# A change to a kernel

A Trainium2 kernel in raw Bass. Each change is traced through the code before it is run; then its result is given, and at the end why.

## The inputs

From the reference program:

~~~python
kernel_name = 'mk_seq_postln_d1_jaxref_r4_38ffe3'
~~~

The reference program's inputs, by name, type and shape:

~~~text
L0_attn_x: float32 [8, 1024, 256]
L0_attn_qkv_w: float32 [768, 256]
L0_attn_proj_w: float32 [256, 256]
L0_attn_proj_b: float32 [256]
L0_attn_curvature: float32 [1, 4, 1, 1]
L0_ffn_scores: float32 [1024, 8]
L0_ffn_expert_weights: float32 [1024, 2]
L0_ffn_expert_indices: int32 [1024, 2]
L0_ffn_w1: float32 [8, 256, 1024]
L0_ffn_w2: float32 [8, 1024, 256]
L0_ffn_bias: float32 [256]
~~~

## The kernel

This version passes the check below. Parts that the changes do not touch are left out, as marked.

~~~python
from contextlib import ExitStack
import numpy as np
import concourse.bass as bass
from concourse import mybir
F32 = mybir.dt.float32
BF16 = mybir.dt.bfloat16
I32 = mybir.dt.int32
ALU = mybir.AluOpType
ACT = mybir.ActivationFunctionType
AX = mybir.AxisListType
P = 128
B, T, C = 8, 1024, 256
H, HD = 16, 16
N_DOT, N_HYP = 6, 4
N_COS = H - N_DOT - N_HYP
HYP0, COS0 = N_DOT, N_DOT + N_HYP
NT = T // P
CK = C // P
HB = 512
GW = P // HD
QPART = (0, 0, 1, 0, 2, 1)
KPART = (0, 1, 0, 2, 0, 1)
NPAIR = len(QPART)
KR = NPAIR * HD
NE, TOPK, FF = 8, 2, 1024
N_TOK = 1024
NROW = N_TOK * TOPK
NTILE = NROW // P + NE - 1
NCOL = NT * TOPK
TINY = 1e-24
# ... lines 31 to 39 stand in the diff
        self.sem = ctx.enter_context(nc.semaphore(name))
        self.per, self.step, self.carried = per, step, carried
    def start(self, engine):
        assert self.carried
        engine.sem_inc(self.sem, self.per * self.step)
    def at(self, turn, k=0):
        return turn * (self.per * self.step) + (k + 1 + self.per * self.carried) * self.step
    def before(self, turn, k=0):
        assert self.carried
        return turn * (self.per * self.step) + (k + 1) * self.step
# ... lines 50 to 56 stand in the diff
        def sem(name):
            return ctx.enter_context(nc.semaphore(name))
        def ev(name, per=1, step=1):
            return Event(ctx, nc, name, per, step)
# ... lines 61 to 77 stand in the diff
        parts = sb("p_parts", [P, 4, 3, T], BF16)
        rest = sb("p_rest", [P, 4, T])
        vt = sb("p_vt", [P, 4, NT, 4, VW])
        ra = sb("p_ra", [P, NR])
        rr = sb("p_rr", [P, NR])
        rt = sb("p_rt", [P, NR])
        trest = sb("p_trest", [NR, P])
# ... lines 85 to 102 stand in the diff
        v_ready, v_copied, v_sent = ev("p_v_ready", 4), ev("p_v_copied", 4), ev("p_v_sent", 1, 16)
        mul_done, rot_ready = ev("p_mul_done", 8), ev("p_rot_ready", 4)
# ... lines 105 to 113 stand in the diff
        @block.sync
        def _(sp):
            def load_x(b):
                if b >= 2:
                    sp.wait_ge(v_ready.sem, v_ready.at(b - 2, 3))
                sp.dma_start(xT[:, b % 2], io["xt"][b].rearrange("(c p) t -> p c t", p=P)).then_inc(x_here[b % 2].sem, 16)
# ... lines 120 to 129 stand in the diff
            def store_roots(b):
# ... lines 131 to 147 stand in the diff
                if b:
                    store_roots(b - 1)
                store_values(b)
                if b:
                    store_parts(b - 1, 2)
# ... lines 153 to 174 stand in the diff
                    if k == 3 and t and b:
                        pe.wait_ge(t_rest.sem, t_rest.at(b - 1))
                    for c in range(CK):
# ... lines 178 to 239 left out
        def _(act):
            act.preload_act_table_set("natural_log_exp_and_others")
            def square(b, k):
                act.wait_ge(qk_ready.sem, qk_ready.at(b, k))
                if b:
                    if k < 2:
                        act.wait_ge(rows_ready.sem, rows_ready.at(b - 1))
                    else:
                        act.wait_ge(norm_ready.sem, norm_ready.at(b - 1))
                act.activation(sq[:, k, :], slot[k][:], ACT.Square).then_inc(sq_ready.sem, 1)
# ... lines 250 to 258 left out
            def high(b, k):
                if k < 2:
                    act.wait_ge(rot_ready.sem, rot_ready.at(b, k))
# ... lines 262 to 268 stand in the diff
                act.activation(parts[:, k, 1, :], rest[:, k, :], ACT.Copy).then_inc(mid_ready.sem, 1)
            def copy_row_sums(b):
                act.wait_ge(rows_ready.sem, rows_ready.at(b))
                if b:
# ... lines 273 to 279 stand in the diff
            def inverse_norms(b):
# ... lines 281 to 284 left out
            def high_roots(b):
                act.wait_ge(t_turned.sem, t_turned.at(b))
                if b:
                    act.wait_ge(tp_sent.sem, tp_sent.at(b - 1))
                act.activation(tp[:, 0, :], slot[3][0:NR, HB:HB + P], ACT.Copy).then_inc(t_hi.sem, 1)
# ... lines 290 to 310 stand in the diff
                copy_values(b, 3)
# ... lines 312 to 314 left out
                copy_row_sums(b)
# ... lines 316 to 321 stand in the diff
            high(B - 1, 3)
            middle_roots(B - 1)
            middle(B - 1, 2)
            middle(B - 1, 3)
        @block.vector
        def _(dve):
# ... lines 328 to 336 stand in the diff
            dve.wait_ge(list_step, 4)
            dve.tensor_tensor_scan(cnt[:, 2].rearrange("p e n -> p (e n)"), lists[:, 3, :],
                                   cnt[:, 1].rearrange("p e n -> p (e n)"), 0.0, ALU.mult, ALU.add).then_inc(list_step, 1)
            dve.wait_ge(list_step, 5)
            dve.tensor_tensor(cnt[:, 1], cnt[:, 2], cnt[:, 1], ALU.subtract).then_inc(list_step, 1)
            dve.wait_ge(list_step, 6)
            dve.tensor_tensor(cnt[:, 0], cnt[:, 0], cnt[:, 1], ALU.add).then_inc(list_step, 1)
            dve.wait_ge(list_step, 7)
            dve.tensor_tensor(cnt[:, 1], cnt[:, 2, :, NCOL - 1:NCOL].to_broadcast([P, NE, NCOL]), grid[:, 4], ALU.is_gt) \
                .then_inc(list_step, 1)
            dve.wait_ge(list_step, 8)
            dve.tensor_reduce(per[:, 0], cnt[:, 1], AX.X, ALU.add).then_inc(list_step, 1)
            dve.memset(per[:, 3], 1.0).then_inc(list_step, 1)
            dve.wait_ge(list_step, 10)
# ... lines 351 to 392 stand in the diff
                if b:
                    dve.wait_ge(lo_ready.sem, lo_ready.at(b - 1, k))
                dve.tensor_tensor(rest[:, k, :], rot[:, k, :], parts[:, k, 0, :], ALU.subtract).then_inc(rest_ready.sem, 1)
# ... lines 396 to 405 left out
            def rest_of_roots(b):
# ... lines 407 to 409 left out
                dve.tensor_tensor(trest[:], slot[3][0:NR, HB:HB + P], tp[:, 0, :], ALU.subtract).then_inc(t_rest.sem, 1)
            def low_roots(b):
                dve.wait_ge(t_mid.sem, t_mid.at(b))
                dve.tensor_tensor(tp[:, 2, :], trest[:], tp[:, 1, :], ALU.subtract).then_inc(t_lo.sem, 1)
# ... lines 414 to 444 stand in the diff
                leave_rest(b, 0)
# ... lines 446 to 451 left out
            low_roots(B - 1)
        @block.gpsimd
        def _(pool):
# ... lines 455 to 472 stand in the diff
                    pool.wait_ge(rt_step.sem, rt_step.at(b, k))
                pool.wait_ge(r_exp.sem, r_exp.at(b))
# ... lines 475 to 484 left out
            for b in range(B):
# ... lines 486 to 490 left out
                low(b, 0)
# ... lines 492 to 498 stand in the diff
        def ev(name, per=1, step=1, carried=False):
            return Event(ctx, nc, name, per, step, carried)
        def sem(name):
            return ctx.enter_context(nc.semaphore(name))
# ... lines 503 to 519 left out
        NU, QH, GK = 8, 32, 64
# ... lines 521 to 588 left out
        for r, (_, _, first_step, steps) in enumerate(ROUNDS):
# ... lines 590 to 598 left out
        for n, at in SUMS.items():
# ... lines 600 to 605 left out
        for at, item in ((25, ("shift",)), (104, ("variance", 0)), (106, ("inverse_root", 0)),
                         (112, ("newton", 0)), (114, ("normalize", 0, 0)), (115, ("normalize", 0, 1)), (116, ("mid_out",)),
                         (121, ("add_bias",)), (123, ("statistics", 1, 0, NT // 2)), (124, ("statistics", 1, NT // 2, NT)),
                         (125, ("variance", 1)), (126, ("inverse_root", 1)), (129, ("newton", 1)),
                         (131, ("normalize", 1, 0)), (132, ("normalize", 1, 1)), (133, ("rows_out",)), (141, ("rows_in",))):
# ... lines 611 to 632 left out
        def last_turn(n, part=1):
# ... lines 634 to 642 left out
        ident = sb("a_ident", [P, P])
        identb = sb("a_identb", [P, P], BF16)
        masks = sb("a_masks", [P, 2, P])
        masksb = sb("a_masksb", [P, 2, P], BF16)
        hmasks = sb("a_hmasks", [P, 2, 2, GK])
        hmaskb = sb("a_hmaskb", [P, 2, GK], BF16)
        curv = sb("a_curv", [P, 1])
        root = sb("a_root", [P, 5])
# ... lines 651 to 658 stand in the diff
        M_ROWS = 4 * NT
        mneg = sb("a_mneg", [P, N_DOT * NT])
# ... lines 661 to 667 left out
        X = sb("a_X", [P, NT, C])
# ... lines 669 to 674 left out
        first = sb("a_first", [P, C])
        sB = [ctx.enter_context(nc.psum_tensor(f"a_s{i}", [P, 2, HB], F32)) for i in range(2)]
        oB = psum("a_o")
        wB = [psum(f"a_w{i}") for i in range(WB)]
# ... lines 679 to 687 stand in the diff
        x_here, x_ready = ev("a_x_here", 1, 16), ev("a_x_ready")
        score = ev("a_score", NQ * 2, carried=True)
        prob = ev("a_prob", NQ * 2, carried=True)
# ... lines 691 to 705 left out
        mid_sent, out_sent = ev("a_mid_sent", 1, 16), ev("a_out_sent", 1, 16)
        first_here, spread_out = sem("a_first_here"), sem("a_spread_out")
        cleared, rows_clear = sem("a_cleared"), sem("a_rows_clear")
# ... lines 709 to 751 stand in the diff
                    c0, c1 = columns_of(r)
                    sp.wait_ge(m_step.sem, m_step.at(b, 5 * r + 4))
                    sp.dma_start(m_parts[c0:c1], mpart[0:c1 - c0, r]).then_inc(m_sent.sem, 16)
                    sp.wait_ge(m_sent.sem, m_sent.at(b, r))
                    for h in hs:
# ... lines 757 to 768 stand in the diff
                pe.wait_ge(prob.sem, prob.at(b, x - 2) if x >= 2 else prob.before(b, 2 * NQ - 2 + x))
# ... lines 770 to 892 left out
            def turn(b, first=False):
                for u, step in enumerate(work):
                    for k, slot in enumerate(step):
                        if u < NQ:
                            if k == 0 and u == 0:
                                pe.wait_ge(qk_here[0].sem, qk_here[0].at(b))
                            if k == 0 and u in (12, 24):
                                here = m_here[u // 24]
                                pe.wait_ge(here.sem, here.at(b))
                            if k % 2 == 0:
                                scores(b, u, k // 2)
                        for item in slot:
                            if not is_late(item):
                                do(b, b, item, wide)
                            elif not first:
                                do(b, b - 1, item, wide)
                            elif item[0] in RINGED:
                                wide_bank(b, wide[item])
                                pe.wait_ge(wide_full.sem, wide_full.at(b, wide[item] - 1) if wide[item] else
# ... lines 912 to 917 stand in the diff
                do(B, B - 1, item, tail_wide)
        @block.scalar
        def _(act):
# ... lines 921 to 923 left out
            act.wait_ge(consts, 16 * NCONST)
# ... lines 925 to 931 stand in the diff
                act.wait_ge(valued.sem, valued.at(b, u - 2) if u >= 2 else valued.before(b, NQ - 2 + u))
                act.wait_ge(score.sem, score.at(b, x))
                act.activation(PT[:, u % 2, 2 * k:2 * k + 2, 0:w], sB[x % 2][:, :, 0:w], ACT.Exp,
                               scale=scale_of(GROUPS[g][2 * k])).then_inc(prob.sem, 1)
# ... lines 936 to 968 left out
            def turn(b, first=False):
                for u, step in enumerate(work):
                    for k, slot in enumerate(step):
                        if u < NQ and k % 2 == 0:
                            exponentials(b, u, k // 2)
                        for item in slot:
                            if not is_late(item):
                                do(b, item)
                            elif not first:
                                do(b - 1, item)
# ... lines 979 to 984 left out
        def _(pool):
# ... lines 986 to 988 left out
            def rows_in(b):
                pool.dma_start(X[:], io["x"][bass.ds(b, 1)].rearrange("o (n p) c -> p (o n) c", p=P)) \
                    .then_inc(x_here.sem, 16)
# ... lines 992 to 1017 left out
                    def step(k, ins):
                        ins.then_inc(rs_step.sem, 1)
                        pool.wait_ge(rs_step.sem, rs_step.at(d, 4 * n + k))
# ... lines 1021 to 1050 left out
            def turn(b, is_first=False, is_last=False):
                for u, step in enumerate(work):
                    if is_first and u == 16:
                        clear_rows()
                    for slot in step:
                        for item in slot:
# ... lines 1057 to 1063 stand in the diff
                                do(b, b - 1, item)
                    if is_last and u % 4 == 1 and u // 4 < NT:
                        load_rows(u // 4)
# ... lines 1067 to 1074 stand in the diff
            for item in tail:
                do(B, B - 1, item)
            pool.wait_ge(spread_out, 16 * NCOL)
            pool.wait_ge(mid_sent.sem, mid_sent.at(B - 1))
            pool.wait_ge(out_sent.sem, out_sent.at(B - 1))
        @block.vector
# ... lines 1081 to 1104 stand in the diff
                x = wide["argument", n, k, pc]
# ... lines 1106 to 1202 left out
                        dve.wait_ge(wide_free.sem, wide_free.at(b, index["project", n1 - 1]))
# ... lines 1204 to 1243 left out
            def turn(b, first=False):
                for step in work:
                    for slot in step:
                        for item in slot:
                            if not is_late(item):
                                do(b, b, item, wide)
                            elif not first:
                                do(b, b - 1, item, wide)
                            elif item[0] in RINGED:
                                dve.wait_ge(wide_full.sem, wide_full.at(b, wide[item]))
                                dve.wait_ge(wide_free.sem, wide_free.at(b, wide[item] - 1) if wide[item] else
# ... lines 1255 to 1260 stand in the diff
                do(B, B - 1, item, tail_wide)
def experts(nc, io, x_mid, route):
    with ExitStack() as ctx:
        def sb(name, shape, dt=F32):
            return ctx.enter_context(nc.sbuf_tensor(name, shape, dt))
        def sem(name):
            return ctx.enter_context(nc.semaphore(name))
# ... lines 1268 to 1272 left out
        ident = sb("e_ident", [P, P])
        bias = sb("e_bias", [P, C])
# ... lines 1275 to 1277 left out
        rows = sb("e_rows", [P, NTILE, C])
# ... lines 1279 to 1299 left out
        block = ctx.enter_context(nc.Block())
# ... lines 1301 to 1400 left out
        def _(dve):
# ... lines 1402 to 1438 left out
            def normalize(a):
                n0, n1 = a * NT // HALVES, (a + 1) * NT // HALVES
                dve.wait_ge(root_ready, 2 * a + 2)
                def step(k, ins):
                    ins.then_inc(ln_chain, 1)
                    dve.wait_ge(ln_chain, 4 * a + k)
# ... lines 1445 to 1449 left out
                for n in range(n0, n1):
                    ins = dve.tensor_scalar(acc[:, n, :], acc[:, n, :], mv[:, n, 0:1], rs[:, 1, n:n + 1],
                                            ALU.subtract, ALU.mult)
                ins.then_inc(normed, 1)
            for a in range(HALVES):
# ... lines 1455 to 1478 stand in the diff
    hmasks = np.stack([np.where(ahead, 1e9, 0.0), ~ahead], 1).astype(np.float32)
    lists = np.zeros((P, 5, NE, NCOL), np.float32)
    lists[:, 0] = (first < second).astype(np.float32).reshape(P, NE, NCOL)
# ... lines 1482 to 1485 left out
    tile_no = np.ascontiguousarray(np.broadcast_to(np.arange(NTILE, dtype=np.float32)[None, :, None], (P, NTILE, NE)))
    return {
        "lists": lists.reshape(P, 5, P),
        "tile_no": tile_no,
# ... lines 1490 to 1497 stand in the diff
def lay_out(L0_attn_x, L0_attn_qkv_w, L0_attn_curvature, L0_attn_proj_w, L0_attn_proj_b, L0_ffn_bias,
# ... lines 1499 to 1514 stand in the diff
    rcurv[:, 2, N_HYP:] = 1.0
# ... lines 1516 to 1531 left out
def build(nc, io):
    def scratch(name, shape, dt=F32):
        return nc.dram_tensor(name, shape, dt, kind="Internal").ap()
    qk_parts = scratch("qk_parts", [B, 2, 3, C, T], BF16)
    t_parts = scratch("t_parts", [B, 3, 2 * N_HYP, T], BF16)
    v_rows = scratch("v_rows", [B, P, 4 * NT * 4 * VW])
    m_parts = scratch("m_parts", [N_DOT * NT, 3, P], BF16)
    x_mid = scratch("x_mid", [B, T, C])
    with ExitStack() as ctx:
# ... lines 1541 to 1548 stand in the diff
    from concourse.bass_utils import run_bass_kernel_spmd
    nc = bacc.Bacc("TRN2", target_bir_lowering=False, num_devices=1)
    arrays = {f"in_{n}": np.asarray(a) for n, a in {**shape_constants(), **lay_out(**inputs)}.items()}
    io = {n[3:]: nc.dram_tensor(n, a.shape, mybir.dt.from_np(a.dtype), kind="ExternalInput").ap()
# ... lines 1553 to 1556 left out
~~~

## The check

Each version is built for the chip and then run in the instruction-level simulator with its race detector on. The run must end, and the outputs must be finite and agree with the reference within bounds. A version can fail by a data race, a semaphore race, a deadlock, NaN or inf, wrong values, a read of memory that it has not written, or a refusal by the build. The simulator fills memory that was never written with NaN and refuses most reads of bytes that still belong to an earlier tile. The race detector takes semaphore waits and drains, with what follows from them, as order. Queue order serves between TensorE's matmuls and transposes, except in the row-tile case below; on another engine it does not order a compute instruction's write after an earlier compute instruction's read, whatever the distance. It also counts as data races, when nothing orders them, two engines on one PSUM bank and 32-partition quadrant, reads included; two matmuls from different row tiles of one tiling mode into one bank and quadrant; and two Pool instructions in which different Q7 cores both read or both write the same 16 partitions, the cores being counted from each operand's start partition. A wait on an engine's compute instruction covers its earlier compute instructions. Most reads of SBUF or PSUM bytes last written under another tensor's name are refused, padding included.

## Change 1, to the kernel above

~~~diff
--- before.py
+++ after.py
@@ -31,9 +31,9 @@
 HYP_GROUP = tuple(range(HYP0, COS0))
 GROUPS = ((12, 13, 14, 15), (10, 11, 4, 5), (0, 1, 2, 3), HYP_GROUP)
 PACKED = tuple(h for g in GROUPS for h in g)
-RUNS = (((0, 0, HYP0, 4), (1, 4, HYP0, 4), (0, 8, 0, 6), (1, 14, 0, 2)),
-        ((0, 0, COS0, 6), (1, 6, COS0, 6), (1, 12, 2, 4)))
-BLOCKS = tuple(tuple((h0, n) for runs in RUNS for of, _, h0, n in runs if of == qk) for qk in range(2))
+BLOCKS = (HYP_GROUP, GROUPS[2], GROUPS[0], tuple(sorted(GROUPS[1])))
+BLOCK_OF = {g: next(i for i, heads in enumerate(BLOCKS) if set(heads) == set(GROUPS[g])) for g in range(4)}
+BR = 4 * HD // 2
 VW = 32
 class Event:
     def __init__(self, ctx, nc, name, per=1, step=1, carried=False):
@@ -50,7 +50,7 @@
 def hold(engine, semaphore, value, passed):
     engine.wait_ge(semaphore, value)
     engine.sem_inc(passed, 1)
-def project(nc, io, qk_parts, t_parts, v_rows, route):
+def project(nc, io, qk_parts, t_parts, v_rows, route, ahead):
     with ExitStack() as ctx:
         def sb(name, shape, dt=F32):
             return ctx.enter_context(nc.sbuf_tensor(name, shape, dt))
@@ -61,17 +61,14 @@
         NR = 2 * N_HYP * NT
         ident = sb("p_ident", [P, P])
         w = sb("p_w", [P, CK, 3 * C])
-        tabs = sb("p_tabs", [P, 2, 2, T])
-        kcurv = sb("p_kcurv", [P, 2])
-        kfac = sb("p_kfac", [P, 1])
+        tabs = sb("p_tabs", [P, 2, T])
         rcurv = sb("p_rcurv", [P, 3, 2 * N_HYP])
-        rmul = sb("p_rmul", [P, 2 * N_HYP])
         radd = sb("p_radd", [P, 2, 2 * N_HYP])
         rowind = sb("p_rowind", [P, 2 * N_HYP])
         blk = sb("p_blk", [P, P])
         nhyp = sb("p_nhyp", [P, 1])
         xT = sb("p_xT", [P, 2, CK, T])
-        prod = sb("p_prod", [P, 2, 4, T])
+        prod = sb("p_prod", [P, 4, T])
         rot = sb("p_rot", [P, 4, T])
         sq = sb("p_sq", [P, 4, T])
         fac = sb("p_fac", [P, T])
@@ -85,18 +82,19 @@
         tp = sb("p_tp", [NR, 3, P], BF16)
         idx = sb("p_idx", [P, NCOL], I32)
         idxf = sb("p_idxf", [P, NCOL])
-        lists = sb("p_lists", [P, 5, P])
-        ends = sb("p_ends", [P, NTILE, NE])
-        mine = sb("p_mine", [P, NE, NCOL])
-        cnt = sb("p_cnt", [P, 3, NE, NCOL])
+        kcurv = rest[:, 0, 0:2 * C].rearrange("p (k c) -> p k c", k=2)
+        lists = rest[:, 1, 0:5 * P].rearrange("p (k n) -> p k n", k=5)
+        mine = rest[:, 1, 5 * P:6 * P].rearrange("p (e n) -> p e n", e=NE)
+        ends = rest[:, 1, 6 * P:6 * P + NTILE * NE].rearrange("p (t e) -> p t e", e=NE)
+        cnt = rest[:, 2, 0:3 * P].rearrange("p (k e n) -> p k e n", k=3, e=NE)
         per = sb("p_per", [P, 4, NE])
         spot = sb("p_spot", [P, NCOL])
         own = sb("p_own", [P, NTILE])
         slot = [ctx.enter_context(nc.psum_tensor(f"p_ps{i}", [P, 2 * HB], F32)) for i in range(4)]
         list_here, list_step, counted = sem("p_list_here"), sem("p_list_step"), sem("p_counted")
         w_first, w_other, small, k_here = sem("p_w_first"), sem("p_w_other"), sem("p_small"), sem("p_k_here")
-        tab_here = [sem(f"p_tab_here{g}") for g in range(2)]
-        NSMALL, NSETUP = 4, 9
+        tab_here, w_scaled = sem("p_tab_here"), sem("p_w_scaled")
+        NSMALL, NSETUP = 4, 4
         setup_dve, padded = sem("p_setup_dve"), sem("p_padded")
         x_here = [ev(f"p_x_here{k}", 1, 16) for k in range(2)]
         qk_ready, sq_ready = ev("p_qk_ready", 4), ev("p_sq_ready", 4)
@@ -105,9 +103,9 @@
         norm_ready, fac_max, fac_ln, fac_exp = ev("p_norm"), ev("p_fac_max"), ev("p_fac_ln"), ev("p_fac_exp")
         scaled = ev("p_scaled", 2)
         hi_ready, rest_ready, mid_ready, lo_ready = ev("p_hi", 4), ev("p_rest_r", 4), ev("p_mid", 4), ev("p_lo", 4)
-        parts_sent = [ev(f"p_parts_sent{k}", len(RUNS[k // 2]), 16) for k in range(4)]
+        parts_sent = [ev(f"p_parts_sent{k}", 4, 16) for k in range(4)]
         rows_ready, rows_copied = ev("p_rows"), ev("p_rows_copied")
-        ra_step, r_ln, r_exp, rt_step = ev("p_ra_step", 3), ev("p_r_ln"), ev("p_r_exp"), ev("p_rt_step", 5)
+        ra_step, r_ln, r_exp, rt_step = ev("p_ra_step", 2), ev("p_r_ln"), ev("p_r_exp"), ev("p_rt_step", 5)
         t_turned, t_hi, t_rest, t_mid, t_lo = ev("p_t_turned"), ev("p_t_hi"), ev("p_t_rest"), ev("p_t_mid"), ev("p_t_lo")
         tp_sent = ev("p_tp_sent", 1, 16)
         block = ctx.enter_context(nc.Block())
@@ -120,10 +118,11 @@
             def store_parts(b, k):
                 g, half = divmod(k, 2)
                 sp.wait_ge(lo_ready.sem, lo_ready.at(b, k))
-                for qk, slot0, h0, n in RUNS[g]:
-                    r0 = h0 * HD + half * n * HD // 2
-                    sp.dma_start(qk_parts[b, qk, :, r0:r0 + n * HD // 2, :].rearrange("s p t -> p s t"),
-                                 parts[slot0 * HD // 2:(slot0 + n) * HD // 2, k]).then_inc(parts_sent[k].sem, 16)
+                for i in range(4):
+                    block, qk = 2 * g + i // 2, i % 2
+                    r0 = (2 * block + half) * BR
+                    sp.dma_start(qk_parts[b, qk, :, r0:r0 + BR, :].rearrange("s p t -> p s t"),
+                                 parts[i * BR:(i + 1) * BR, k]).then_inc(parts_sent[k].sem, 16)
             def store_values(b):
                 sp.wait_ge(v_copied.sem, v_copied.at(b, 3))
                 sp.dma_start(v_rows[b], vt[:].rearrange("p g n h w -> p (g n h w)")).then_inc(v_sent.sem, 16)
@@ -131,17 +130,24 @@
                 sp.wait_ge(t_lo.sem, t_lo.at(b))
                 sp.dma_start(t_parts[b].rearrange("s r (n c) -> (r n) s c", c=P), tp[:]).then_inc(tp_sent.sem, 16)
             sp.dma_start(idx[:], io["e_idx"]).then_inc(list_here, 16)
-            sp.dma_start(lists[:], io["lists"]).then_inc(list_here, 16)
-            sp.dma_start(ends[:], io["tile_no"]).then_inc(list_here, 16)
+            sp.dma_start(lists, io["lists"]).then_inc(list_here, 16)
+            sp.dma_start(ends, io["tile_no"]).then_inc(list_here, 16)
             sp.dma_start(w[:, :, 0:C], io["w_qkv"][:, :, 0:C]).then_inc(w_first, 16)
+            sp.dma_start(kcurv, io["kcurv"]).then_inc(k_here, 16)
             load_x(0)
-            sp.dma_start(kcurv[:], io["kcurv"]).then_inc(k_here, 16)
-            sp.dma_start(tabs[:, 0], io["tabs"][:, 0]).then_inc(tab_here[0], 16)
+            sp.dma_start(tabs[:], io["tabs"]).then_inc(tab_here, 16)
             sp.dma_start(w[:, :, C:3 * C], io["w_qkv"][:, :, C:3 * C]).then_inc(w_other, 16)
-            sp.dma_start(tabs[:, 1], io["tabs"][:, 1]).then_inc(tab_here[1], 16)
             for dst, name in ((ident, "ident"), (rcurv, "rcurv"), (rowind, "rowind"), (blk, "blk")):
                 sp.dma_start(dst[:], io[name]).then_inc(small, 16)
             sp.dma_start(nhyp[:], io["nhyp"]).then_inc(w_other, 16)
+            def load_ahead(step):
+                if step == 0:
+                    for k in range(4):
+                        sp.wait_ge(parts_sent[k].sem, parts_sent[k].at(0, 3))
+                    sp.wait_ge(tp_sent.sem, tp_sent.at(0))
+                for g, buf, lo, hi, src in ahead["loads"][step::AHEAD]:
+                    sp.dma_start(buf[lo:hi, src[0]:src[1], :], src[2]).then_inc(ahead["qk_here"][g].sem, 16)
+            AHEAD = 4
             for b in range(B):
                 if b + 1 < B:
                     load_x(b + 1)
@@ -153,22 +159,24 @@
                     store_parts(b - 1, 3)
                 store_parts(b, 0)
                 store_parts(b, 1)
+                if 2 <= b < 2 + AHEAD:
+                    load_ahead(b - 2)
             store_roots(B - 1)
             store_parts(B - 1, 2)
             store_parts(B - 1, 3)
             for k in range(4):
-                sp.wait_ge(parts_sent[k].sem, parts_sent[k].at(B - 1, len(RUNS[k // 2]) - 1))
+                sp.wait_ge(parts_sent[k].sem, parts_sent[k].at(B - 1, 3))
             sp.wait_ge(v_sent.sem, v_sent.at(B - 1))
             sp.wait_ge(tp_sent.sem, tp_sent.at(B - 1))
         @block.tensor
         def _(pe):
             pe.wait_ge(list_here, 16 * 3)
             pe.wait_ge(list_step, 2)
-            pe.matmul(slot[0][:, 0:P], lists[:, 0, :], mine[:].rearrange("p e n -> p (e n)"), start=True, stop=True)
-            pe.matmul(slot[0][:, HB:HB + P], lists[:, 1, :], mine[:].rearrange("p e n -> p (e n)"), start=True, stop=True) \
+            pe.matmul(slot[0][:, 0:P], lists[:, 0, :], mine.rearrange("p e n -> p (e n)"), start=True, stop=True)
+            pe.matmul(slot[0][:, HB:HB + P], lists[:, 1, :], mine.rearrange("p e n -> p (e n)"), start=True, stop=True) \
                 .then_inc(counted, 1)
             pe.wait_ge(list_step, 4)
-            pe.wait_ge(w_first, 16)
+            pe.wait_ge(w_scaled, 3)
             def product(b, k):
                 ps = slot[k]
                 for t in range(0, T, HB):
@@ -262,7 +270,7 @@
                 else:
                     act.wait_ge(scaled.sem, scaled.at(b, k - 2))
                 if b:
-                    act.wait_ge(parts_sent[k].sem, parts_sent[k].at(b - 1, len(RUNS[k // 2]) - 1))
+                    act.wait_ge(parts_sent[k].sem, parts_sent[k].at(b - 1, 3))
                 act.activation(parts[:, k, 0, :], rot[:, k, :], ACT.Copy).then_inc(hi_ready.sem, 1)
             def middle(b, k):
                 act.wait_ge(rest_ready.sem, rest_ready.at(b, k))
@@ -273,7 +281,7 @@
                     act.wait_ge(rt_step.sem, rt_step.at(b - 1, 4))
                 act.activation(ra[:], slot[1][:, 0:NR], ACT.Copy).then_inc(rows_copied.sem, 1)
             def row_roots(b):
-                act.wait_ge(ra_step.sem, ra_step.at(b, 2))
+                act.wait_ge(ra_step.sem, ra_step.at(b, 1))
                 act.activation(rr[:], ra[:], ACT.Ln).then_inc(r_ln.sem, 1)
                 act.wait_ge(r_ln.sem, r_ln.at(b))
                 act.activation(rr[:], rr[:], ACT.Exp, scale=-0.5).then_inc(r_exp.sem, 1)
@@ -290,21 +298,19 @@
             def middle_roots(b):
                 act.wait_ge(t_rest.sem, t_rest.at(b))
                 act.activation(tp[:, 1, :], trest[:], ACT.Copy).then_inc(t_mid.sem, 1)
+            square(0, 0)
+            square(0, 1)
+            act.wait_ge(padded, 2)
             for b in range(B):
-                square(b, 0)
-                square(b, 1)
-                if b == 0:
-                    act.wait_ge(padded, 2)
-                else:
+                if b:
                     high_roots(b - 1)
                     high(b - 1, 2)
                     high(b - 1, 3)
+                    middle_roots(b - 1)
                 square(b, 2)
                 square(b, 3)
                 copy_values(b, 0)
                 copy_values(b, 1)
-                if b:
-                    middle_roots(b - 1)
                 high(b, 0)
                 copy_values(b, 2)
                 high(b, 1)
@@ -316,6 +322,9 @@
                 middle(b, 0)
                 row_roots(b)
                 middle(b, 1)
+                if b + 1 < B:
+                    square(b + 1, 0)
+                    square(b + 1, 1)
                 inverse_norms(b)
             high_roots(B - 1)
             high(B - 1, 2)
@@ -328,9 +337,15 @@
             dve.wait_ge(list_here, 16 * 3)
             dve.tensor_copy(idxf[:], idx[:]).then_inc(list_step, 1)
             dve.wait_ge(list_step, 1)
-            grid = lists[:].rearrange("p k (e n) -> p k e n", e=NE)
-            dve.tensor_tensor(mine[:], idxf[:].unsqueeze(1).to_broadcast([P, NE, NCOL]), grid[:, 2], ALU.is_equal) \
+            grid = lists.rearrange("p k (e n) -> p k e n", e=NE)
+            dve.tensor_tensor(mine, idxf[:].unsqueeze(1).to_broadcast([P, NE, NCOL]), grid[:, 2], ALU.is_equal) \
                 .then_inc(list_step, 1)
+            dve.wait_ge(w_first, 16)
+            dve.wait_ge(k_here, 16)
+            dve.tensor_tensor(kcurv[:, 1], kcurv[:, 1], kcurv[:, 0], ALU.subtract).then_inc(w_scaled, 1)
+            dve.wait_ge(w_scaled, 1)
+            for c in range(CK):
+                dve.tensor_tensor(w[:, c, 0:C], w[:, c, 0:C], kcurv[:, 1], ALU.mult).then_inc(w_scaled, 1)
             dve.wait_ge(counted, 1)
             dve.tensor_copy(cnt[:, 0].rearrange("p e n -> p (e n)"), slot[0][:, 0:P]).then_inc(list_step, 1)
             dve.tensor_copy(cnt[:, 1].rearrange("p e n -> p (e n)"), slot[0][:, HB:HB + P]).then_inc(list_step, 1)
@@ -351,42 +366,37 @@
             dve.tensor_tensor_scan(per[:, 1], per[:, 3], per[:, 0], 0.0, ALU.mult, ALU.add).then_inc(list_step, 1)
             dve.wait_ge(list_step, 11)
             dve.tensor_tensor(per[:, 2], per[:, 1], per[:, 0], ALU.subtract).then_inc(list_step, 1)
-            dve.tensor_tensor(ends[:], per[:, 1].unsqueeze(1).to_broadcast([P, NTILE, NE]), ends[:], ALU.is_le) \
+            dve.tensor_tensor(ends, per[:, 1].unsqueeze(1).to_broadcast([P, NTILE, NE]), ends, ALU.is_le) \
                 .then_inc(list_step, 1)
             dve.wait_ge(list_step, 13)
             dve.tensor_scalar(per[:, 2], per[:, 2], float(P), None, ALU.mult).then_inc(list_step, 1)
-            dve.tensor_reduce(own[:], ends[:], AX.X, ALU.add).then_inc(list_step, 1)
+            dve.tensor_reduce(own[:], ends, AX.X, ALU.add).then_inc(list_step, 1)
             dve.wait_ge(list_step, 15)
             dve.tensor_scalar(route["own"][:], own[:], float(NE - 1), None, ALU.min).then_inc(list_step, 1)
             dve.tensor_tensor(cnt[:, 0], cnt[:, 0], per[:, 2].unsqueeze(2).to_broadcast([P, NE, NCOL]), ALU.add) \
                 .then_inc(list_step, 1)
             dve.wait_ge(list_step, 17)
-            dve.tensor_tensor(cnt[:, 0], cnt[:, 0], mine[:], ALU.mult).then_inc(list_step, 1)
+            dve.tensor_tensor(cnt[:, 0], cnt[:, 0], mine, ALU.mult).then_inc(list_step, 1)
             dve.wait_ge(list_step, 18)
             dve.tensor_reduce(spot[:], cnt[:, 0].rearrange("p e n -> p n e"), AX.X, ALU.add).then_inc(list_step, 1)
             dve.wait_ge(list_step, 19)
             dve.tensor_copy(route["pos"][:], spot[:]).then_inc(list_step, 1)
             dve.wait_ge(list_step, 20)
-            dve.wait_ge(tab_here[0], 16)
-            dve.wait_ge(k_here, 16)
-            dve.tensor_tensor(kfac[:], kcurv[:, 1:2], kcurv[:, 0:1], ALU.subtract).then_inc(setup_dve, 1)
-            dve.wait_ge(setup_dve, 1)
-            dve.tensor_scalar(tabs[:, 0], tabs[:, 0], kfac[:], None, ALU.mult).then_inc(setup_dve, 1)
-            dve.wait_ge(setup_dve, 2)
+            dve.wait_ge(tab_here, 16)
             def multiply(b, k):
                 g, half = divmod(k, 2)
-                if b:
-                    dve.wait_ge(rot_ready.sem, rot_ready.at(b - 1, 2 * g + 1))
                 dve.wait_ge(sq_ready.sem, sq_ready.at(b, k))
                 for i in range(2):
-                    dve.tensor_tensor(prod[:, g, 2 * half + i, :], slot[k][:], tabs[:, g, i, :], ALU.mult) \
+                    if g or b:
+                        dve.wait_ge(rot_ready.sem, rot_ready.at(b, i) if g else rot_ready.at(b - 1, 2 + i))
+                    dve.tensor_tensor(prod[:, 2 * half + i, :], slot[k][:], tabs[:, i, :], ALU.mult) \
                         .then_inc(mul_done.sem, 1)
             def rotate(b, g):
                 if b:
                     dve.wait_ge(rest_ready.sem, rest_ready.at(b - 1, 2 * g + 1))
                 dve.wait_ge(mul_done.sem, mul_done.at(b, 4 * g + 3))
-                dve.tensor_tensor(rot[:, 2 * g, :], prod[:, g, 0, :], prod[:, g, 3, :], ALU.add).then_inc(rot_ready.sem, 1)
-                dve.tensor_tensor(rot[:, 2 * g + 1, :], prod[:, g, 2, :], prod[:, g, 1, :], ALU.subtract) \
+                dve.tensor_tensor(rot[:, 2 * g, :], prod[:, 0, :], prod[:, 3, :], ALU.add).then_inc(rot_ready.sem, 1)
+                dve.tensor_tensor(rot[:, 2 * g + 1, :], prod[:, 2, :], prod[:, 1, :], ALU.subtract) \
                     .then_inc(rot_ready.sem, 1)
             def leave_rest(b, k):
                 dve.wait_ge(hi_ready.sem, hi_ready.at(b, k))
@@ -414,31 +424,25 @@
             def row_constants():
                 dve.wait_ge(small, 16 * NSMALL)
                 dve.reciprocal(radd[:, 0], rcurv[:, 0]).then_inc(setup_dve, 1)
-                dve.tensor_tensor(rmul[:], rcurv[:, 0], rcurv[:, 0], ALU.mult).then_inc(setup_dve, 1)
                 dve.tensor_tensor(radd[:, 1], rcurv[:, 0], rcurv[:, 2], ALU.mult).then_inc(setup_dve, 1)
-                dve.wait_ge(setup_dve, 5)
+                dve.wait_ge(setup_dve, 2)
                 dve.tensor_tensor(radd[:, 0], radd[:, 0], rcurv[:, 1], ALU.mult).then_inc(setup_dve, 1)
-                dve.tensor_tensor(rmul[:], rmul[:], rcurv[:, 2], ALU.mult).then_inc(setup_dve, 1)
-                dve.wait_ge(setup_dve, 7)
+                dve.wait_ge(setup_dve, 3)
                 dve.tensor_tensor(radd[:, 0], radd[:, 0], radd[:, 1], ALU.add).then_inc(setup_dve, 1)
-                dve.tensor_tensor(rmul[:], rmul[:], rcurv[:, 1], ALU.add).then_inc(setup_dve, 1)
             for b in range(B):
                 multiply(b, 0)
+                multiply(b, 1)
                 if b:
                     rest_of_roots(b - 1)
-                multiply(b, 1)
-                if b:
                     scale(b - 1)
                 rotate(b, 0)
-                if b:
-                    low_roots(b - 1)
-                else:
-                    dve.wait_ge(tab_here[1], 16)
+                if b == 0:
                     dve.wait_ge(w_other, 16 * 2)
                     row_constants()
                 multiply(b, 2)
                 multiply(b, 3)
                 if b:
+                    low_roots(b - 1)
                     leave_rest(b - 1, 2)
                     leave_rest(b - 1, 3)
                 rotate(b, 1)
@@ -455,18 +459,18 @@
             pool.memset(vt[:], 0.0).then_inc(padded, 1)
             pool.wait_ge(padded, 1)
             pool.memset(vt[:, :, :, :, HD:HD + 1], 1.0).then_inc(padded, 1)
+            pool.wait_ge(padded, 2)
+            pool.memset(ahead["K"][KR:KR + 3, 0:N_DOT, :], 1.0).then_inc(ahead["ones"], 1)
+            pool.wait_ge(ahead["ones"], 1)
             pool.wait_ge(setup_dve, NSETUP)
-            def by_row(tile):
-                return tile.unsqueeze(2).to_broadcast([P, 2 * N_HYP, NT])
             def clamp_rows(b):
                 def step(k, ins):
                     ins.then_inc(ra_step.sem, 1)
                     pool.wait_ge(ra_step.sem, ra_step.at(b, k))
                 grid = ra[:].rearrange("p (r n) -> p r n", n=NT)
                 pool.wait_ge(rows_copied.sem, rows_copied.at(b))
-                step(0, pool.tensor_tensor(grid, grid, by_row(rmul[:]), ALU.mult))
-                step(1, pool.tensor_tensor(grid, grid, by_row(radd[:, 0]), ALU.add))
-                step(2, pool.tensor_scalar(ra[:], ra[:], TINY, None, ALU.max))
+                step(0, pool.tensor_tensor(grid, grid, radd[:, 0].unsqueeze(2).to_broadcast([P, 2 * N_HYP, NT]), ALU.add))
+                step(1, pool.tensor_scalar(ra[:], ra[:], TINY, None, ALU.max))
             def roots(b):
                 def step(k, ins):
                     ins.then_inc(rt_step.sem, 1)
@@ -492,7 +496,23 @@
                 low(b, 1)
             low(B - 1, 2)
             low(B - 1, 3)
-def attend(nc, io, qk_parts, t_parts, v_rows, m_parts, x_mid, route):
+def head_loads(g, runs, b, qk_parts, t_parts, Qb, Kb):
+    found, block = [], BLOCK_OF[g]
+    for qk, buf, order in ((0, Qb, QPART), (1, Kb, KPART)):
+        for r, part in enumerate(order):
+            src = qk_parts[bass.ds(b, 1), qk, part, 2 * BR * block:2 * BR * (block + 1), :]
+            src = src.rearrange("o (d h) t -> d (o h) t", d=HD)
+            for h0, h1 in runs:
+                i0 = BLOCKS[block].index(h0)
+                found.append((g, buf, r * HD, (r + 1) * HD, (h0, h1, src[:, i0:i0 + h1 - h0, :])))
+    if g == 3:
+        for i in range(NPAIR):
+            for buf, first, order in ((Qb, 0, QPART), (Kb, N_HYP, KPART)):
+                found.append((g, buf, KR + i, KR + i + 1,
+                              (HYP0, COS0, t_parts[bass.ds(b, 1), order[i], first:first + N_HYP, :])))
+    return found
+HEAD_RUNS = {0: ((12, 16),), 1: ((4, 6), (10, 12)), 3: ((HYP0, COS0),), 2: ((0, 4),)}
+def attend(nc, io, qk_parts, t_parts, v_rows, m_parts, x_mid, route, ahead):
     with ExitStack() as ctx:
         def sb(name, shape, dt=F32):
             return ctx.enter_context(nc.sbuf_tensor(name, shape, dt))
@@ -651,8 +671,7 @@
         wproj = sb("a_wproj", [P, CK, C])
         bias = sb("a_bias", [P, C])
         bias2 = sb("a_bias2", [P, C])
-        Qb = sb("a_Q", [P, H, T], BF16)
-        Kb = sb("a_K", [P, H, T], BF16)
+        Qb, Kb = ahead["Q"], ahead["K"]
         V = sb("a_V", [P, 4, NT, 4, VW])
         PT = sb("a_PT", [P, 2, 4, HB])
         mx = sb("a_mx", [P, 2, N_DOT * NT])
@@ -679,9 +698,9 @@
         consts, setup, act_setup = sem("a_consts"), sem("a_setup"), sem("a_act_setup")
         dve_passed, pool_passed, sp_passed = sem("a_dve_passed"), sem("a_pool_passed"), sem("a_sp_passed")
         pe_passed = sem("a_pe_passed")
-        NCONST = 8
-        NLOAD = {0: 12, 1: 24, 2: 18, 3: 24}
-        qk_here = {g: ev(f"a_qk_here{g}", 1, 16 * NLOAD[g]) for g in range(4)}
+        NCONST, NOTHER = 5, 3
+        others = sem("a_others")
+        qk_here = ahead["qk_here"]
         m_sent = ev("a_m_sent", 2, 16)
         m_here = [ev(f"a_m_here{r}", 1, 16 * len(hs)) for r, (hs, _, _, _) in enumerate(ROUNDS)]
         v_here = {g: ev(f"a_v_here{g}", 1, 16) for g in range(4)}
@@ -709,43 +728,32 @@
         block = ctx.enter_context(nc.Block())
         @block.sync
         def _(sp):
-            for dst, name in ((ident, "ident"), (masks, "masks"), (hmasks, "hmasks"), (curv, "acurv"), (wproj, "w_proj"),
-                              (bias, "proj_b"), (bias2, "ffn_b")):
+            for dst, name in ((ident, "ident"), (masks, "masks"), (hmasks, "hmasks"), (curv, "acurv")):
                 sp.dma_start(dst[:], io[name]).then_inc(consts, 16)
             sp.dma_start(root[:, 0:1], io["acurv"]).then_inc(consts, 16)
-            with nc.Fori(0, B, engines=[sp.engine], hint_back_edge=True) as b:
-                def heads(g, runs):
-                    for qk, buf, order in ((0, Qb, QPART), (1, Kb, KPART)):
-                        for r, part in enumerate(order):
-                            for h0, h1 in runs:
-                                for first, n in BLOCKS[qk]:
-                                    a, z = max(h0, first), min(h1, first + n)
-                                    if a >= z:
-                                        continue
-                                    src = qk_parts[bass.ds(b, 1), qk, part, first * HD:(first + n) * HD, :]
-                                    sp.dma_start(buf[r * HD:(r + 1) * HD, a:z, :],
-                                                 src.rearrange("o (d h) t -> d (o h) t", d=HD)[:, a - first:z - first, :]) \
-                                        .then_inc(qk_here[g].sem, 16)
+            def turn(b, first=False):
+                def heads(g):
+                    if not first:
+                        for _, buf, lo, hi, (a, z, src) in head_loads(g, HEAD_RUNS[g], b, qk_parts, t_parts, Qb, Kb):
+                            sp.dma_start(buf[lo:hi, a:z, :], src).then_inc(qk_here[g].sem, 16)
                 def values(g):
                     sp.dma_start(V[:, g].rearrange("p n h w -> p (n h w)"),
                                  v_rows[bass.ds(b, 1), :, g * NT * 4 * VW:(g + 1) * NT * 4 * VW]
                                  .rearrange("o p f -> (o p) f")).then_inc(v_here[g].sem, 16)
                 sp.wait_ge(valued.sem, valued.before(b, 11))
-                heads(0, ((12, 16),))
+                heads(0)
                 values(0)
                 hold(sp, valued.sem, valued.before(b, 23), sp_passed)
-                heads(1, ((4, 6), (10, 12)))
+                heads(1)
                 values(1)
                 hold(sp, wide_full.sem, wide_full.before(b, wide[last_argument]), sp_passed)
-                heads(3, ((HYP0, COS0),))
-                for i in range(NPAIR):
-                    for buf, first, order in ((Qb, 0, QPART), (Kb, N_HYP, KPART)):
-                        sp.dma_start(buf[KR + i:KR + i + 1, HYP0:COS0, :],
-                                     t_parts[bass.ds(b, 1), order[i], first:first + N_HYP, :]) \
-                            .then_inc(qk_here[3].sem, 16)
+                heads(3)
                 hold(sp, valued.sem, valued.before(b, NQ - 1), sp_passed)
-                heads(2, ((0, 4),))
+                heads(2)
                 values(2)
+                if first:
+                    for dst, name in ((wproj, "w_proj"), (bias, "proj_b"), (bias2, "ffn_b")):
+                        sp.dma_start(dst[:], io[name]).then_inc(others, 16)
                 sp.wait_ge(wide_full.sem, ring_before(wide_full, b, ("hyp_values", HYP_TILES[-1])))
                 values(3)
                 for r, (hs, _, _, _) in enumerate(ROUNDS):
@@ -757,12 +765,16 @@
                         sp.dma_start(Qb[KR:KR + 3, h, :].rearrange("r (i c) -> r i c", c=P),
                                      m_parts[h * NT:(h + 1) * NT].rearrange("i r c -> r i c")) \
                             .then_inc(m_here[r].sem, 16)
+            turn(0, first=True)
+            with nc.Fori(1, B, engines=[sp.engine], hint_back_edge=True) as b:
+                turn(b)
         @block.tensor
         def _(pe):
             for e in (score, valued, wide_full):
                 e.start(pe)
             pe.wait_ge(consts, 16 * NCONST)
-            pe.wait_ge(setup, 4)
+            pe.wait_ge(ahead["ones"], 1)
+            pe.wait_ge(setup, 3)
             def scores(b, u, k):
                 g, c, j, t0, w = quad(u)
                 x = 2 * u + k
@@ -912,6 +924,7 @@
                                            wide_full.before(b, n_wide - 1))
                                 pe.sem_inc(wide_full.sem, 1)
             turn(0, first=True)
+            pe.wait_ge(others, 16 * NOTHER)
             with nc.Fori(1, B, engines=[pe.engine], hint_back_edge=True) as b:
                 turn(b)
             for item in tail:
@@ -925,7 +938,7 @@
             act.activation(root[:, 4:5], curv[:], ACT.Ln).then_inc(act_setup, 1)
             act.wait_ge(act_setup, 1)
             act.activation(root[:, 0:1], root[:, 4:5], ACT.Exp, scale=0.5).then_inc(act_setup, 1)
-            act.wait_ge(setup, 8)
+            act.wait_ge(setup, 7)
             def exponentials(b, u, k):
                 g, c, j, t0, w = quad(u)
                 x = 2 * u + k
@@ -1057,7 +1070,7 @@
                             if item[0] == "rows_in":
                                 if not is_first:
                                     hold(pool, out_sent.sem, out_sent.at(b - 1), pool_passed)
-                                    rows_in(b)
+                                rows_in(b)
                             elif not is_late(item):
                                 do(b, b, item)
                             elif not is_first:
@@ -1067,8 +1080,8 @@
                     if is_last and u % 4 == 3 and u // 4 < NT:
                         spread_rows(u // 4)
             o_moved.start(pool)
-            rows_in(0)
             turn(0, is_first=True)
+            pool.wait_ge(others, 16 * NOTHER)
             with nc.Fori(1, B - 1, engines=[pool.engine], hint_back_edge=True) as b:
                 turn(b)
             turn(B - 1, is_last=True)
@@ -1081,24 +1094,23 @@
         def _(dve):
             for e in (wide_free, o_copied):
                 e.start(dve)
-            dve.memset(Kb[KR:KR + 3, 0:N_DOT, :], 1.0).then_inc(setup, 1)
             dve.memset(mx[:], -3.0e38).then_inc(setup, 1)
             dve.wait_ge(consts, 16 * NCONST)
-            dve.wait_ge(setup, 2)
+            dve.wait_ge(setup, 1)
             dve.tensor_copy(identb[:], ident[:])
             dve.tensor_copy(hmaskb[:], hmasks[:, 0])
             dve.memset(PTh[GK:P, NT - 1:NT + 1, :, 0:GK], 0.0).then_inc(setup, 1)
             dve.tensor_copy(masksb[:], masks[:]).then_inc(setup, 1)
             dve.wait_ge(act_setup, 2)
             dve.reciprocal(root[:, 1:2], root[:, 0:1]).then_inc(setup, 1)
+            dve.wait_ge(setup, 4)
+            dve.tensor_tensor(root[:, 1:2], root[:, 1:2], curv[:], ALU.mult).then_inc(setup, 1)
             dve.wait_ge(setup, 5)
-            dve.tensor_tensor(root[:, 1:2], root[:, 1:2], curv[:], ALU.mult).then_inc(setup, 1)
+            dve.tensor_tensor(root[:, 1:2], root[:, 1:2], root[:, 0:1], ALU.add).then_inc(setup, 1)
             dve.wait_ge(setup, 6)
-            dve.tensor_tensor(root[:, 1:2], root[:, 1:2], root[:, 0:1], ALU.add).then_inc(setup, 1)
-            dve.wait_ge(setup, 7)
             dve.tensor_scalar(root[:, 2:3], root[:, 4:5], 0.5, None, ALU.mult)
             dve.tensor_scalar(root[:, 3:4], root[:, 1:2], 0.5e-6, None, ALU.mult).then_inc(setup, 1)
-            dve.wait_ge(setup, 8)
+            dve.wait_ge(setup, 7)
             def clamp(b, n, k, pc):
                 _, _, at, pcs = segments(n)[k]
                 s0, w = pcs[pc]
@@ -1255,6 +1267,7 @@
                                             wide_free.before(b, n_wide - 1))
                                 dve.sem_inc(wide_free.sem, 1)
             turn(0, first=True)
+            dve.wait_ge(others, 16 * NOTHER)
             with nc.Fori(1, B, engines=[dve.engine], hint_back_edge=True) as b:
                 turn(b)
             for item in tail:
@@ -1455,24 +1468,15 @@
                 mix(a)
                 normalize(a)
 def shape_constants():
-    dim = np.zeros((2, P), np.int64)
-    owner = np.zeros((2, P, 2), np.int64)
-    for g, runs in enumerate(RUNS):
-        for qk, slot0, h0, n in runs:
-            for d in range(HD // 2):
-                for h in range(n):
-                    row = slot0 * HD // 2 + d * n + h
-                    dim[g, row] = d
-                    owner[g, row] = qk, h0 + h
+    dim, spot, row = np.arange(P) % BR // 4, np.arange(P) % 4, np.arange(P) // BR
     pos = np.arange(T, dtype=np.float32)
     inv = (np.float32(1.0) / np.float32(10000.0) ** (np.arange(0, HD, 2, dtype=np.float32) / np.float32(HD))).astype(np.float32)
-    ang = (pos[None, None, :] * inv[dim][:, :, None]).astype(np.float32)
-    tabs = np.stack([np.cos(ang), np.sin(ang)], 2).transpose(1, 0, 2, 3).astype(np.float32)
-    kind, head = owner[0].T
-    rowind = ((head[:, None] == HYP0 + np.arange(2 * N_HYP)[None, :] % N_HYP)
-              & (kind[:, None] == np.arange(2 * N_HYP)[None, :] // N_HYP)).astype(np.float32)
-    cos_rows = owner[1, :, 1] >= COS0
-    blk = (owner[1][:, None, :] == owner[1][None, :, :]).all(2) & cos_rows[None, :]
+    ang = (pos[None, :] * inv[dim][:, None]).astype(np.float32)
+    tabs = np.stack([np.cos(ang), np.sin(ang)], 1).astype(np.float32)
+    rowind = (4 * row + spot)[:, None] == np.arange(2 * N_HYP)[None, :]
+    head = np.array([BLOCKS[2 + r // 2][h] for r, h in zip(row, spot)])
+    cos_rows = head >= COS0
+    blk = ((4 * row + spot)[:, None] == (4 * row + spot)[None, :]) & cos_rows[None, :]
     first, second = np.arange(P)[:, None], np.arange(P)[None, :]
     masks = np.stack([np.where(second < first, -1e25, 0.0), np.where(second > first, -1e25, 0.0)], 1).astype(np.float32)
     ahead = np.arange(64)[None, None, :] > 32 * np.arange(2)[None, :, None] + np.arange(P)[:, None, None] % 32
@@ -1490,8 +1494,8 @@
         "masks": masks,
         "hmasks": hmasks,
         "ident": np.eye(P, dtype=np.float32),
-        "tabs": np.ascontiguousarray(tabs),
-        "rowind": rowind,
+        "tabs": tabs,
+        "rowind": rowind.astype(np.float32),
         "blk": blk.astype(np.float32),
         "nhyp": (~cos_rows).astype(np.float32)[:, None],
     }
@@ -1499,16 +1503,15 @@
             L0_ffn_w1, L0_ffn_w2, L0_ffn_expert_indices, L0_ffn_expert_weights, L0_ffn_scores):
     w = np.asarray(L0_attn_qkv_w)
     packed = np.concatenate([np.arange(h * HD, h * HD + HD) for h in PACKED])
-    rows = [qk * C + (h0 + h) * HD + half * HD // 2 + d for runs in RUNS for half in range(2)
-            for qk, _, h0, n in runs for d in range(HD // 2) for h in range(n)]
+    rows = [qk * C + h * HD + half * HD // 2 + d for g in range(2) for half in range(2)
+            for heads in BLOCKS[2 * g:2 * g + 2] for qk in range(2) for d in range(HD // 2) for h in heads]
     w_all = np.concatenate([w[rows], w[2 * C:][packed]], 0)
     curv = np.asarray(L0_attn_curvature).reshape(-1)
-    kcurv = np.zeros((P, 2), np.float32)
+    kcurv = np.zeros((P, 2, 2, 4, HD // 2, 4), np.float32)
     kcurv[:, 1] = 1.0
-    for d in range(HD // 2):
-        at = N_HYP * HD // 2 + d * N_HYP
-        kcurv[at:at + N_HYP, 0] = curv
-        kcurv[at:at + N_HYP, 1] = 0.0
+    kcurv[:, 0, :, 1] = curv
+    kcurv[:, 1, :, 1] = 0.0
+    kcurv = kcurv.reshape(P, 2, C)
     rcurv = np.zeros((P, 3, 2 * N_HYP), np.float32)
     rcurv[:, 0] = np.concatenate([curv, curv])
     rcurv[:, 1, 0:N_HYP] = 1.0
@@ -1541,8 +1544,15 @@
         route = {"xs": scratch("xs", [NTILE * P, C]), "ys": scratch("ys", [NTILE * P, C]),
                  "pos": ctx.enter_context(nc.sbuf_tensor("r_pos", [P, NCOL], I32)),
                  "own": ctx.enter_context(nc.sbuf_tensor("r_own", [P, NTILE], I32))}
-        project(nc, io, qk_parts, t_parts, v_rows, route)
-        attend(nc, io, qk_parts, t_parts, v_rows, m_parts, x_mid, route)
+        with ExitStack() as inner:
+            Qb = inner.enter_context(nc.sbuf_tensor("Q", [P, H, T], BF16))
+            Kb = inner.enter_context(nc.sbuf_tensor("K", [P, H, T], BF16))
+            loads = {g: head_loads(g, runs, 0, qk_parts, t_parts, Qb, Kb) for g, runs in HEAD_RUNS.items()}
+            ahead = {"Q": Qb, "K": Kb, "loads": [load for g in HEAD_RUNS for load in loads[g]],
+                     "ones": ctx.enter_context(nc.semaphore("ones")),
+                     "qk_here": {g: Event(ctx, nc, f"qk_here{g}", 1, 16 * len(loads[g])) for g in HEAD_RUNS}}
+            project(nc, io, qk_parts, t_parts, v_rows, route, ahead)
+            attend(nc, io, qk_parts, t_parts, v_rows, m_parts, x_mid, route, ahead)
         experts(nc, io, x_mid, route)
 def kernel(**inputs):
     import concourse.bacc as bacc
~~~

### Trace

1. The diff, in its order.
- Constants: `RUNS` goes; `BLOCKS` is redefined; `BLOCK_OF` and `BR` = 32 arrive.
- `project`: one `tabs` [P,2,T], one `prod` [P,4,T]; `kcurv`, `lists`, `mine`, `ends`, `cnt` become views of `rest`. `kfac` and `rmul` go. New semaphore `w_scaled`; `parts_sent` counts 4; `ra_step` 2; `NSETUP` 4.
- SP: four stores per part, and `load_ahead` in turns 2 to 5.
- ACT: squares 0 and 1 of the next batch move ahead of `inverse_norms`; `middle_roots` moves up.
- DVE: scales `w`, new `prod` waits, `low_roots` later. Pool: memset of K's ones.
- `attend`: Q and K come from outside, `setup` counts drop by one, `consts` 8 becomes 5 plus `others` 3, SP peels turn 0, and `rows_in(0)` moves into turn 0.
- Host tables reordered; `build` allocates Q and K around both phases.

2. Does `project` fit with Q and K (64 KiB) alive? Large tensors per partition: w 6, tabs 8, xT 16, prod 16, rot 16, sq 16, fac 4, parts 24, rest 16, vt 16 = 138 KiB; with Q and K 202 KiB = 206,848 bytes. Small ones: ident 512, blk 512, rcurv 96, radd 64, rowind 32, nhyp 4, per 128, spot 64, own 92, ra/rr/rt 768, trest 512, tp 768, idx and idxf 128, route 156: 3,836. Sum 210,684. The Trainium skill's SBUF page gives about 208 KiB usable on trn2, 212,992 bytes. About 2.3 KiB remains, more than rounding of these few tensors takes.

3. Views in `rest`. Plane 1: lists 0:640, mine 640:768, ends 768:952, below 1024. Plane 0: kcurv 0:512. Plane 2: cnt 0:384. All bytes are written under `p_rest`. `leave_rest(0,k)` overwrites them later on DVE. Is the old kcurv read finished? PE waits `w_scaled` 3 before the first product, then `qk_ready`, `sq_ready`, `mul_done`, `rot_ready`, `hi_ready` lead back to DVE. The lists, ends, mine and cnt reads carry `list_step` increments, and `wait_ge(list_step, 20)` covers them; PE's reads of `lists` are covered by `counted`. Ordered.

4. Weight scaling. `kcurv[:,1] - kcurv[:,0]` increments to 1, is waited on, then c = 0 and 1 give 2 and 3. The host array (P,2,2,4,8,4) sets index 1 of the axis of 4, block 0 with qk = 1, which is hyperbolic K; 2*4*32 = 256 = C. Values: -curv there, 1 elsewhere. Squares now carry curv² for K, so `rmul` (1 for Q, curv² for K) is absorbed; `radd` stays 1/c for Q and c for K. Counts: 1, 2, wait 2, 3, wait 3, 4 = `NSETUP`.

5. Shared `prod`. Rotation 2g reads planes 0 and 3, rotation 2g+1 reads 2 and 1. Batch 0, g = 0: no earlier reader. `multiply(0,2)`: plane 0 waits `rot_ready.at(0,0)`, plane 1 waits `at(0,1)`. `multiply(0,3)` writes 2 (reader index 1) and 3 (reader 0); both waits have already passed. In batch 5, g = 0, the waits are `at(4,2)` and `at(4,3)`, matching readers 2 and 3. `rotate` waits mul_done 4g+3. Every reuse is covered.

6. Could the moved squares deadlock? ACT in turn b ends: row_roots(b), middle(b,1), square(b+1,0), square(b+1,1), inverse_norms(b). The squares need products (b+1,0) and (b+1,1), plus `rows_ready(b)`. Sum copying and values copying precede them on ACT, and the root chain has its `r_exp`. DVE turn b+1 does multiply 0 and 1 (squares done), then rest_of_roots(b) after `high_roots(b)`, then scale(b), whose `fac_exp` comes from inverse_norms(b). `middle_roots(b)` needs t_rest, which DVE gives without later ACT work. `low_roots` after multiply(b+1,3) needs only `t_mid`; PE's wait inside product 3, before its second half, is on t_rest. PE's order between products is left out; the printed edges hold no cycle.

7. Stored layout. Row order is g, half, block, qk, d, h, so partition block i is (block 2g + i//2, qk i%2), exactly as `store_parts` writes; r0 = (2*block+half)*32 puts d 0..7 then 8..15. `head_loads` reads 64 rows as d=16, h=4. Group 1 uses block 3 = (4,5,10,11): index(4)=0, index(10)=2. `rowind` picks row groups 0 and 1 (Q and K hyperbolic); `blk` uses blocks 2 and 3. These agree.

8. `load_ahead`. Counts: group 0 12, group 1 24, group 3 12+12, group 2 12; 72 in four slices of 18. At b = 2 SP waits each `parts_sent[k].at(0,3)` = 64. Could batch 1 or 2 increments meet it? Store (1,k) follows `lo_ready(1,k)`, which follows ACT's `high(1,k)`, which waits for those 64. So batch 0 landed before any later increment. `tp_sent` goes the same way through `high_roots(1)`. The completion rule of the skill's DMA page, that only the full count means landed, is respected. Both head tuples unpack as (lo, hi, (h0,h1,src)).

9. K's ones: partitions 96..98, heads 0..5; the loads touch rows 0..95, or 96..107 for heads 6..9. No overlap. Pool's memset starts at partition 96, so its cores differ from those of `vt`; `wait_ge(padded, 2)` before it and `wait_ge(ones, 1)` after it separate them. PE waits `ones` in `attend`.

10. `attend` setup: mx 1, PTh 2, masksb 3, reciprocal 4, then 5, 6, 7. PE waits 3 (masksb included), ACT and DVE wait 7. `consts`: ident, masks, hmasks, curv, root = 5. SP turn 0 skips heads, so `qk_here` holds exactly one batch; turns 1 to 7 add one each.

11. Late constants. wproj, bias and bias2 arrive under `others`; PE, DVE and Pool wait 48 after turn 0. Are they read inside turn 0? X of batch b is loaded only at slot 141 of turn b, so row work on it falls in the next turn, and late items are skipped with `first`. The definition of `is_late` is left out. `rows_in(0)` at slot 141 follows the same timing as later batches. SP issues `others` before any wait on turn-0 work beyond the carried starts and ring, so nothing circular appears.

12. Weighing: no fault found. The riskiest new access is the early read of `qk_parts[0]` into Q and K, closed by the `parts_sent[k].at(0, 3)` waits together with ACT's same wait before each reuse. The remaining risks are the thin SBUF margin and the unprinted PE order. The forecast is that the version passes.

Verdict before the run: it passes the check (chance of passing: 80 in 100).

### Result

The version passed the check. It also gave the right result on a Trainium2 chip.

## Why change 1 passed

A near version failed with a data race:

~~~text
RaceCondition: Serialization hazard (Pool instruction with Q7 core 6 writing SBUF partitions 96-111 then Pool instruction with Q7 core 0 writing SBUF partitions 96-111): the earlier instruction is Pool instruction #6 and engine Pool is only synchronized with Pool instructions through #5 when the current instruction issues; two Q7 cores both reading, or both writing, the same 16 SBUF partitions at the same time can corrupt data and hang the Pool engine (seen on trn2 hardware). Make the Pool engine wait for the earlier instruction's completion before it issues the current one.
Earlier instruction:
[cut]
~~~

From that version to this one:

~~~diff
--- before.py
+++ after.py
@@ -460,5 +460,7 @@
             pool.wait_ge(padded, 1)
             pool.memset(vt[:, :, :, :, HD:HD + 1], 1.0).then_inc(padded, 1)
+            pool.wait_ge(padded, 2)
             pool.memset(ahead["K"][KR:KR + 3, 0:N_DOT, :], 1.0).then_inc(ahead["ones"], 1)
+            pool.wait_ge(ahead["ones"], 1)
             pool.wait_ge(setup_dve, NSETUP)
             def clamp_rows(b):
~~~

The easiest break is on Pool, where the new `pool.memset(ahead["K"][KR:KR + 3, 0:N_DOT, :], 1.0)` follows two memsets of `vt`. `vt` starts at partition 0, so core 6 writes partitions 96 to 111. `KR` is 96 and the cores are counted from the operand's start, so core 0 writes the K rows 96 to 98, inside the same 16 partitions. Queue order does not separate the cores: the check and the message give this rule, and the GPSIMD page says consecutive Pool instructions are no barrier between cores.

The near version lacked `pool.wait_ge(padded, 2)` and `pool.wait_ge(ahead["ones"], 1)`. Its message names core 6 writing 96-111, then core 0 writing 96-111, with Pool synchronized only through #5. The earlier instruction #6 is likely the `vt` memset to 1.0, since `wait_ge(padded, 1)` covers only the one before it. The first added wait closes that pair. The second orders the K memset before later Pool work whose operands start at partition 0; that pair alone was not run.

The early reads of `qk_parts` are ordered by `parts_sent[k].at(0, 3)`, 64 for each of four semaphores. Batch 1 cannot add to them early, because ACT's `high` first waits for the same 64.

The trace in hindsight. Step 9 decided it: it saw that the cores differ and named both waits, though step 12 ranked the early DRAM read as riskier.

Step 9 is false in "96..107 for heads 6..9": `KR + i` with `NPAIR` = 6 gives rows 96..101. The heads still do not overlap 0..5, so its finding stands.

The other recounted figures hold: 210,684 bytes, 72 loads in slices of 18, `NSETUP` 4 and `setup` 7.

Step 6 rested partly on the left-out PE order, and step 11 on the left-out `is_late` and work schedule. The pass settles the space margin and, for the simulator, those orders and the late constants. The chip run separately gave the right result.

To carry over. When a memset starting at a nonzero partition is added on Pool beside instructions starting at partition 0, count the Q7 cores from each operand's start and look for a completion wait on both sides of the new instruction.
